# A change to a kernel

A Trainium2 kernel in raw Bass. Each change is traced through the code before it is run; then its result is given, and at the end why.

## The inputs

The reference program's inputs, by name, type and shape:

~~~text
x: float32 [6250, 256]
src: int32 [100000]
dst: int32 [100000]
L0_gnn_W: float32 [512, 256]
L0_gnn_b: float32 [256]
L0_mix_t: float32 [4]
L0_mix_w_qkv: float32 [256, 384]
L0_mix_mem_kv: float32 [2, 4, 32, 4]
L0_mix_w_out: float32 [128, 256]
L0_mix_b_out: float32 [256]
L0_mix_g_out: float32 [256]
L0_mix_g_pre: float32 [256]
L0_ffn_Wr: float32 [256, 8]
L0_ffn_br: float32 [8]
L0_ffn_ln_g: float32 [8, 256]
L0_ffn_ln_b: float32 [8, 256]
L0_ffn_W1: float32 [8, 256, 1024]
L0_ffn_b1: float32 [8, 1024]
L0_ffn_W2: float32 [8, 1024, 256]
L0_ffn_b2: float32 [8, 256]
~~~

## The kernel

This version passes the check below. Parts that the changes do not touch are left out, as marked.

~~~python
from contextlib import ExitStack
import concourse.bass as bass
from concourse import mybir
F32 = mybir.dt.float32
BF16 = mybir.dt.bfloat16
F32R = mybir.dt.float32r
I32 = mybir.dt.int32
U32 = mybir.dt.uint32
ALU = mybir.AluOpType
ACT = mybir.ActivationFunctionType
AX = mybir.AxisListType.X
ds = bass.ds
P = 128
N = 6250
D = 256
# ... lines 16 to 21 left out
EJ, EP = 7, EROWS // 7
NOWHERE = 1 << 20
QUAD = 4
# ... lines 25 to 39 left out
ACCW = D + 2
# ... lines 41 to 45 left out
EXPERTS, HIDDEN = 8, 1024
HC = HIDDEN // P
MT = 2 * P
# ... lines 49 to 65 left out
    def after(self, ins):
        self.count = self.count + 1
        ins.then_inc(self.sem, 1)
        self.eng.wait_ge(self.sem, self.count)
def until(eng, sem, value):
    if isinstance(value, int) and value <= 0:
        return
    eng.wait_ge(sem, value)
# ... lines 74 to 87 left out
def build_program(nc, x, src, dst, gnn_W, gnn_b, w_qkv, mem_kv, w_out, b_out, g_out, g_pre,
                  Wr, br, ln_g, ln_b, W1, b1, W2, b2, out):
    ctx = ExitStack()
    with ctx:
        def sb(name, shape, dt=F32):
            return ctx.enter_context(nc.sbuf_tensor(name, shape, dt))
        def shared(name, shape):
            with nc.sbuf_tensor(name + "_lent", shape, F32) as lent:
                pass
            return lent, sb(name, shape)
# ... lines 98 to 108 left out
        w1s = sb("w1s", [P, EXPERTS * DC * HIDDEN])
        w2s, w2s_r = shared("w2s", [P, EXPERTS * HC * D])
# ... lines 111 to 113 left out
        def lend(stage, n):
            at = taken[stage]
            taken[stage] += n
            assert taken[stage] <= EXPERTS * HC * D
            return (w1s if stage == "t" else w2s)[:, at:at + n]
        x_all = w1s[:, 0:NT * D].rearrange("p (t d) -> p t d", d=D)
        kv_all = w1s[:, 0:NT * KVW].rearrange("p (t w) -> p t w", w=KVW)
        xn_flat = lend("a", 6 * D)
        xn = [xn_flat[:, 2 * D * h:2 * D * (h + 1)].rearrange("p (t d) -> p t d", d=D) for h in range(LN_BUFS)]
        zs_flat = lend("a", 6 * D)
        zs = [zs_flat[:, 2 * D * h:2 * D * (h + 1)].rearrange("p (t d) -> p t d", d=D) for h in range(LN_BUFS)]
        xnT_flat = lend("a", 6 * D)
        xnT = [xnT_flat[:, 2 * D * h:2 * D * (h + 1)].rearrange("p (t d) -> p t d", d=D) for h in range(LN_BUFS)]
        w_neigh = lend("a", DC * D).rearrange("p (c d) -> p c d", c=DC)
        ring = w2s[:, RING_AT:RING_END]
        ring_rows = ring.rearrange("p (k w) -> p k w", w=ACCW)
        ed_flat = lend("t", EJ * 2 * P)
        ed = ed_flat.bitcast(I32).rearrange("p (j k e) -> p j k e", j=EJ, k=2)
        ed_f = ed_flat.rearrange("p (j k e) -> p j k e", j=EJ, k=2)
        steps_flat = lend("t", 2 * QUAD * P)
        steps_i = steps_flat.bitcast(I32).rearrange("p (c n) -> p c n", c=2)
        steps_f = steps_flat.rearrange("p (c n) -> p c n", c=2)
        thrL, thrF, Lr, has, turns_of, shift, delta, gap = (lend("t", NT) for _ in range(8))
        quads_flat = lend("t", 2 * NT)
        firstlast = lend("t", 2 * EJ)
# ... lines 139 to 144 left out
        G = sb("G", [P, 8, ACCW])
# ... lines 146 to 164 left out
        next_first = sort1[:, 26:27].bitcast(I32)
        QW = HC * D // SPLITS
        w2raw, w2hi, w2lo = (w2s[:, k * QW:(k + 1) * QW] for k in range(3))
        w2_parts = W2.rearrange("e (q c p) n -> e q p c n", q=SPLITS, p=P)
        ident = sb("ident", [P, P])
        iota = sb("iota", [P, P])
        before = sb("before", [P, P], BF16)
        ones_b = sb("ones_b", [P, P], BF16)
        xTs = sb("xTs", [P, D])
# ... lines 174 to 180 stand in the diff
        cnt = sb("cnt", [P, EXPERTS], BF16)
        used = [0]
        def tiny(n):
            used[0] += n
            assert used[0] <= 200
            return small[:, used[0] - n:used[0]]
        early = lend("b", 8 * HID)
        ek = early.rearrange("p (t d) -> p t d", t=8)
# ... lines 189 to 196 stand in the diff
        rows_i = rows_f.bitcast(I32)
# ... lines 198 to 204 stand in the diff
            n = RT * D
            return [v[:, k * n:(k + 1) * n].rearrange("p (t w) -> p t w", w=D) for k in range(2)]
        ub_first = [w2s[:, k * FIRST * D:(k + 1) * FIRST * D].rearrange("p (t w) -> p t w", w=D) for k in (0, 1)]
        ub_second = [v.rearrange("p (t w) -> p t w", w=D) for v in (G_rest, bacc)]
        ub_a, ub_b, ub_c = (ub(w2s[:, 2 * RT * D * k:2 * RT * D * (k + 1)]) for k in range(3))
        ub_of = [ub_first, ub_second, ub_b, ub_c] + [(ub_a, ub_b)[g % 2] for g in range(4, GROUPS)]
        xT6 = G_flat[:, 0:RT * D].rearrange("p (t w) -> p t w", w=D)
        squares = S_flat.bitcast(BF16)[:, 0:RT * D].rearrange("p (t w) -> p t w", w=D)
        moe_at = {"acc": 0, "w2s": 4 * RT * D}
        acc_r_flat = acc_r[:, :, :].rearrange("p t w -> p (t w)")
        def moe_room(n, where, flat):
            moe_at[where] += n
            assert moe_at[where] <= {"acc": NT * PAYW, "w2s": EXPERTS * HC * D}[where]
            return flat[:, moe_at[where] - n:moe_at[where]]
        def inacc(n, flat=acc_flat):
            return moe_room(n, "acc", flat)
        def inw2s(n):
# ... lines 222 to 228 stand in the diff
        w1_end = moe_at["acc"]
        hhi, hlo = (inw2s(HC * MT) for _ in range(2))
        b1c = [inacc(HC) for _ in range(2)]
        wid = [inacc(4).rearrange("p (j k) -> p j k", k=2) for _ in range(2)]
        nid = [inacc(2).bitcast(I32) for _ in range(2)]
        raw = [G_flat[:, k * 2 * MT:(k + 1) * 2 * MT] for k in range(2)]
# ... lines 235 to 241 stand in the diff
        iota8 = tiny(EXPERTS)
        padpos = tiny(EXPERTS)
        padpos_i = tiny(EXPERTS).bitcast(I32)
        idcol = tiny(NT)
        br_bc = tiny(EXPERTS)
        lng = tiny(EXPERTS * DC)
        lnb = tiny(EXPERTS * DC).rearrange("p (c e) -> p c e", c=DC)
        small2 = sb("small2", [P, 330])
        used2 = [0]
# ... lines 251 to 297 left out
        tile_table = tiny3(2)
        padrow = acc[:, NT, :]
        small4 = sb("small4", [P, 6 * RT * EXPERTS])
        oh1, oh2, wv, wt, rk, pp = (small4[:, k * RT * EXPERTS:(k + 1) * RT * EXPERTS].rearrange("p (t e) -> p t e", e=EXPERTS)
                                    for k in range(6))
        picked = sb("picked", [P, RT, EXPERTS], BF16)
        dcnt = sb("dcnt", [P, EXPERTS])
        bank = [ctx.enter_context(nc.psum_tensor(f"bank{i}", [P, 512], F32)) for i in range(8)]
        x_bank, z_bank = bank[0:LN_BUFS], bank[LN_BUFS:2 * LN_BUFS]
# ... lines 307 to 313 stand in the diff
            ctx_ready ctxT_mm ctxT_ready M2_mm M2_ready
            xb_in sb_in s_made qu_mm qu_evac q_sub q_exp q_ready qT_mm qT_sb o_mm o_evac o_nrm bu_ready bu_out u_out
            w1_in w2raw_in w2_split w2_out bf_mm bf_evac fold_done b1_mm late_free
            y_ready nrm_ready x1_ready ve_ready sd_done scale_ready pay_x xT_mm xT_ready
            lg_mm pick_ready e2_ready rank_mm pay_ready
            zero_set mtab_cnt padpos_ready mtab_ready mtab_mm moetab_set zrows
            pads_out xT2_mm xs_ready xe_free w1hi_ready w1_ready h_mm h_hi h_split l2_done ys_ready y_add""".split()
        s = {n: sem(n) for n in names}
        pair = {n: [sem(f"{n}{h}") for h in range(2)] for n in (
# ... lines 323 to 355 left out
        def expert_of(eng, t):
            return eng.value_load(moetab[0:1, ds(P + t, 1)], min_val=0, max_val=EXPERTS - 1)
        def w1_part(e, q):
            return w1s[:, ds(e * (DC * HIDDEN), DC * HIDDEN)].rearrange("p (k n) -> p k n", n=HIDDEN)[:, :, q * PART:(q + 1) * PART]
# ... lines 360 to 376 left out
        def split(eng, links, hi, lo, v):
            links.after(eng.tensor_copy(hi.bitcast(F32R), v))
            return eng.tensor_tensor(lo.bitcast(F32R), v, hi, ALU.subtract)
        def pad_rows(eng, e):
            r = eng.value_load(padpos_i[0:1, e:e + 1], min_val=0, max_val=PADROW - MT)
            eng.dma_start(bucket_d[ds(r, MT), :].rearrange("(j p) w -> p j w", p=P),
                          padrow.rearrange("p (o w) -> p o w", o=1).to_broadcast([P, 2, PAYW])).then_inc(s["pads_out"], 16)
# ... lines 384 to 387 left out
        def _(sp):
            def load_x(n):
                t0, nt = tiles_of(n)
                until(sp, x_in[n % X_AHEAD], 16 * (n // X_AHEAD))
# ... lines 392 to 426 left out
            def store_b(t):
                sp.wait_ge(s["bu_ready"], t + 1)
                sp.dma_start(bu_d[ds(t, 1), :, 0:D].rearrange("o p d -> (o p) d"), b_s).then_inc(s["bu_out"], 16)
            def io_b(t, first=False, last=False):
                if not last:
                    sp.wait_ge(s["qu_mm"], t + 1)
                    sp.dma_start(xTs[:, :], xnT_d[ds(t + 1, 1)].rearrange("o p d -> (o p) d")).then_inc(s["xb_in"], 16)
                sp.wait_ge(s["qu_evac"], t + 1)
                sp.dma_start(bu_d[ds(t, 1), :, D:2 * D].rearrange("o p d -> (o p) d"), u_s).then_inc(s["u_out"], 16)
# ... lines 436 to 438 left out
            def io_load(t, to, frm):
                io_b(t)
                sp.dma_start(to, frm).then_inc(s["w1_in"], 16)
            def w1_of(e):
                return (w1s[:, ds(e * (DC * HIDDEN), DC * HIDDEN)].rearrange("p (c n) -> p c n", c=DC),
                        W1[ds(e, 1)].rearrange("o (c p) n -> p (o c) n", p=P))
            def store_split(e, q, n):
                sp.wait_ge(s["w2_split"], n + 1)
                for k, frm in enumerate((w2hi, w2lo)):
                    at = ((q // 2 * 2 + k) * 2 + q % 2) * QW
                    sp.dma_start(w2_d[ds(e, 1), :, at:at + QW].rearrange("o p n -> (o p) n"), frm).then_inc(s["w2_out"], 16)
            def io_split(t, q):
# ... lines 451 to 457 left out
                sp.dma_start(w2raw.rearrange("p (c n) -> p c n", n=D),
                             w2_parts[ds(e, 1), q].rearrange("o p c n -> p (o c) n")).then_inc(s["w2raw_in"], 16)
# ... lines 460 to 480 left out
            sp.wait_ge(s["u_out"], 16 * NT)
            sp.wait_ge(s["bu_out"], 16 * NT)
            sp.wait_ge(s["acc_done"], TURNS)
            load_ub(2)
            load_ub(3)
            for g in range(GROUPS):
                t0, nt = GROUP_AT[g], GROUP_LEN[g]
                sp.wait_ge(s["x1_ready"], g + 1)
# ... lines 489 to 494 stand in the diff
                sp.dma_start(xe[h], bucket_d[ds(r, MT), :].rearrange("(j p) w -> p j w", p=P)).then_inc(pair["xe_in"][h], 16)
            def load_xes(turn):
                for h in range(2):
                    load_xe(2 * turn + h, h, turn)
            sp.wait_ge(s["moetab_set"], 1)
            for g in (EARLY_GROUP - 1, EARLY_GROUP):
                sp.wait_ge(pair["scattered"][g % 2], scattered_by(g))
            for t in range(3):
# ... lines 503 to 516 left out
        def _(pool):
# ... lines 518 to 520 left out
            iota_f(pcol, [[0, 1]], 0, 1)
# ... lines 522 to 605 left out
            def load_w2l(t, g):
                e = expert_of(pool, t)
# ... lines 608 to 611 left out
                pool.dma_start(w2l[g].bitcast(F32R), w2_d[ds(e, 1), :, g * n:(g + 1) * n].rearrange("o p n -> (o p) n")
# ... lines 613 to 619 left out
            def add_y(t, par, j):
                pool.wait_ge(s["ys_ready"], t + 1)
                until(pool, s["y_add"], 16 * (2 * t + j))
                stand_alone(pool, s["waits_passed"])
                pool.indirect_dma_start(out=out[:, :], out_offset=bass.IndirectOffsetOnAxis(ap=nid[par][:, j:j + 1], axis=0),
                                        in_=ys[par][:, j, :], in_offset=None, compute_op=ALU.add).then_inc(s["y_add"], 16)
            def moe(i, par):
                for g in range(2):
                    if in_range(i, -1):
                        add_y(i - 1, 1 - par, g)
# ... lines 630 to 637 left out
        def _(act):
# ... lines 639 to 644 left out
            def norm_x(to, t):
                return act.activation(to, x_all[:, t, :], ACT.Identity, scale=rstd[:, t:t + 1], bias=mean_var[:, t, 0:1])
            def unit_xn(n):
                t0, nt = tiles_of(n)
                act.wait_ge(s["ln_ready"], n + 1)
                until(act, s["xnT_mm"], n + 1 - LN_BUFS)
# ... lines 651 to 653 left out
            def unit_xnT(n):
# ... lines 655 to 657 left out
                until(act, s["z_mm"], n + 1 - LN_BUFS)
# ... lines 659 to 667 left out
            def zero_acc(n):
                w = 2 * PAYW
                return act.activation(acc_flat[:, n * w:(n + 1) * w], zero1.to_broadcast([P, w]), ACT.Copy)
# ... lines 671 to 692 left out
            with act.If(act.value_load(flag[0:1, 0:1], min_val=0, max_val=1) > 0):
# ... lines 694 to 696 left out
                def feed(row):
                    until(act, s["row_out"], 32 * row)
                    with nc.allow_non_contiguous_dma(reason="one edge per partition"):
                        act.dma_start(edge.rearrange("e (o k) -> e o k", o=1), kept_d[:, ds(row, 1), :].rearrange("k o e -> e o k")).then_inc(s["row_in"], 16)
# ... lines 701 to 718 left out
            act.wait_ge(s["rstd_ready"], 1)
            act.activation(r16[:, :], rstd1, ACT.Sqrt).then_inc(s["sd_ready"], 1)
            def late_weights():
                for to, frm in ((w_qu[:, :, HID:HID + D], gnn_W[0:D, :].rearrange("(c p) n -> p c n", p=P)),
                                (w_qu[:, :, 0:HID], w_qkv[:, 0:HID].rearrange("(c p) n -> p c n", p=P)),
                                (bg_bc[:, :], gnn_b.rearrange("(o d) -> o d", o=1).to_broadcast([P, D])),
                                (bo_bc[:, :], b_out.rearrange("(o d) -> o d", o=1).to_broadcast([P, D])),
                                (go_bc[:, :], g_out.rearrange("(o d) -> o d", o=1).to_broadcast([P, D])),
                                (br_bc, br.rearrange("(o d) -> o d", o=1).to_broadcast([P, EXPERTS])),
# ... lines 728 to 735 stand in the diff
                    for c in range(DC):
                        act.dma_start(lng.rearrange("p (e c) -> p e c", c=DC)[:, :, c:c + 1],
                                      ln_g[:, c * P:(c + 1) * P].rearrange("e (p o) -> p e o", o=1)).then_inc(s["weights_in"], 16)
                        yield
                        act.dma_start(lnb[:, c, :], ln_b[:, c * P:(c + 1) * P].rearrange("e p -> p e")).then_inc(s["weights_in"], 16)
                        yield
                    act.dma_start(mkT[:, :], mem_kv[0].rearrange("h d m -> m (h d)")).then_inc(s["weights_in"], 16)
                    yield
                    act.dma_start(mv1[:, 0:HID], mem_kv[1].rearrange("h d m -> m (h d)")).then_inc(s["weights_in"], 16)
                    yield
            def norm_a(t):
                until(act, s["xaT_mm"], t)
                norm_x(xr, t).then_inc(s["xa_norm"], 1)
            def copy_a(t):
                act.wait_ge(s["xaT_mm"], t + 1)
                until(act, s["kv_mm"], t)
                until(act, s["xa_out"], 16 * t)
                act.activation(xTs[:, :], bank[5][:, 0:D], ACT.Copy).then_inc(s["xa_ready"], 1)
            def kv(t):
                act.wait_ge(s["kv_mm"], t + 1)
                act.activation(kv_all[:, ds(t, 1), 0:2 * HID].rearrange("p o w -> p (o w)"), bank[4][:, 0:2 * HID], ACT.Copy,
                               scale=r16[:, ds(t, 1)]).then_inc(s["kv_act"], 1)
            norm_a(0)
            copy_a(0)
            act.wait_ge(s["rstd_ready"], 2)
            weights = late_weights()
# ... lines 762 to 786 left out
            def copy_qT(t):
                act.wait_ge(s["qT_mm"], t + 1)
                until(act, s["o_mm"], t)
# ... lines 790 to 795 left out
            def mix_and_fold(t):
# ... lines 797 to 800 left out
                w = w1s[:, ds(j * HIDDEN, HIDDEN)]
                act.activation(w, w, ACT.Copy, scale=lng[:, ds(j, 1)]).then_inc(s["fold_done"], 1)
# ... lines 803 to 832 left out
            def r_xT(g):
                nt = GROUP_LEN[g]
                until(act, s["lg_mm"], g)
# ... lines 836 to 862 left out
            e0 = expert_of(act, 0)
# ... lines 864 to 866 left out
            def moe(i, par):
                if in_range(i, 2):
                    e = expert_of(act, i + 2)
                if in_range(i, 1):
                    act.wait_ge(s["xs_ready"], i + 2)
                for q in range(MOE_PARTS):
                    n = MOE_PARTS * (i + 1) + q
                    if in_range(i, 1):
                        act.wait_ge(s["h_mm"], n + 1)
                        until(act, s["h_split"], n - 1)
                        for k in range(2):
                            g = act.activation(raw[q % 2][:, k * MT:(k + 1) * MT], bank[q][:, k * MT:(k + 1) * MT], ACT.Gelu,
                                               bias=b1c[1 - par][:, 2 * q + k:2 * q + k + 1])
# ... lines 880 to 884 left out
                    if in_range(i, 1):
                        act.wait_ge(s["act_links"], gelu_done)
                        until(act, s["l2_done"], n - MOE_PARTS + 1)
# ... lines 888 to 893 left out
        def _(dve):
            L = Links(dve, s["dve_links"])
            pads = ed[96:EP]
            dve.memset(zero1, 0.0).then_inc(s["zero_set"], 1)
            dve.memset(pads[:, :, 0, :], 0)
            dve.memset(pads[:, :, 1, :], NOWHERE)
            dve.memset(epad[0:1, 0:D], 0)
            dve.memset(epad[0:1, D:2 * D], NOWHERE)
            dve.memset(x_all[:, NT - 1, :], 0.0).then_inc(s["consts_dve"], 1)
            dve.memset(ones_b[:, :], 1.0)
# ... lines 904 to 910 stand in the diff
            for hd in range(HEADS):
                a = dve.memset(headmask[hd * HD:(hd + 1) * HD, hd * HD:(hd + 1) * HD], SCALE)
            L.after(a)
# ... lines 914 to 922 stand in the diff
                for tt in range(nt):
                    a = dve.bn_stats(bst6[:, 2 * (n % LN_BUFS) + tt, :], x_all[:, t0 + tt, :])
                L.after(a)
                stand_alone(dve, s["waits_passed"])
                for tt in range(nt):
                    a = dve.bn_aggr(mean_var[:, t0 + tt, :], bst6[:, 2 * (n % LN_BUFS) + tt, :])
                a.then_inc(s["var_ready"], 1)
            def scales(n):
                t0, nt = tiles_of(n)
# ... lines 932 to 960 left out
            def sort_edges():
# ... lines 962 to 969 left out
                SL.after(dve.tensor_scalar(tiles, tiles_i, float(NT), None, ALU.min))
                SL.after(dve.memset(hot, 0.0))
                def count(b):
                    SL.after(dve.tensor_scalar(steps_flat[0:EP, 0:EJ * P], tiles, iota[0:EP, ds(b, 1)], None, ALU.is_equal))
                    SL.after(dve.tensor_reduce(hot[0:EP, ds(b, 1)], steps_flat[0:EP, 0:EJ * P], AX, ALU.add))
# ... lines 975 to 979 left out
                SL.after(dve.tensor_tensor(base, cum, ranks, ALU.subtract))
                def sort_row(row):
                    dve.wait_ge(s["row_in"], 16 * (row + 1))
                    SL.after(dve.tensor_scalar(tile_i, edge[:, 1:2], 7, None, ALU.logical_shift_right))
                    SL.after(dve.tensor_scalar(tile_f, tile_i, float(NT), None, ALU.min))
                    dve.tensor_scalar(hot, iota[:, 0:BUCKETS], tile_f, None, ALU.is_equal).then_inc(s["row_hot"], 1)
# ... lines 986 to 991 left out
                    dve.tensor_scalar(at_i[:, 1:2], pos_f, float(EROWS * P), None, ALU.add).then_inc(s["row_pos"], 1)
# ... lines 993 to 1008 left out
            def step_counts():
# ... lines 1010 to 1014 left out
                L.after(dve.tensor_scalar(quads_i[:, NT:2 * NT], bank[7][:, 0:NT], float(QUAD - 1), None, ALU.add))
# ... lines 1016 to 1018 left out
                L.after(dve.tensor_tensor(turns_of, last, first, ALU.subtract))
                L.after(dve.tensor_tensor(turns_of, turns_of, has, ALU.mult))
                L.after(dve.tensor_tensor_scan(cend, ones49, turns_of, 0.0, ALU.mult, ALU.add))
                L.after(dve.tensor_tensor(shift, first, cend, ALU.subtract))
                L.after(dve.tensor_tensor(shift, shift, turns_of, ALU.add))
                L.after(dve.tensor_tensor(delta[:, 0:NT - 1], shift[:, 1:NT], shift[:, 0:NT - 1], ALU.subtract))
# ... lines 1025 to 1031 left out
                L.after(dve.tensor_scalar(qcol, qcol, float(QUADS - 1), None, ALU.min))
                dve.tensor_scalar(qcol_i, qcol, float(QUADS), None, ALU.add).then_inc(s["qcol_ready"], 1)
                dve.tensor_copy(slot_i, qcol)
                dve.tensor_scalar(d128, tcol, float(P), None, ALU.mult)
            def step_columns():
                first = quads_flat[:, 0:NT]
                dve.wait_ge(s["qcol_ready"], 1)
                dve.tensor_scalar(cols[:, 0:2], tcol, float(PAYW), None, ALU.mult)
# ... lines 1040 to 1042 left out
                dve.tensor_scalar(cols[:, 2:4], slot_i, float(QW_RING), None, ALU.mult)
# ... lines 1044 to 1048 left out
            def turned_src():
                to = srcT.rearrange("e (p j) -> e j p", j=EJ)
                dve.wait_ge(s["stepT_ready"], 1)
                for b, j0, j1 in ((6, 0, 4), (7, 4, EJ)):
                    a = dve.tensor_copy(to[:, j0:j1, :], bank[b][:, 0:(j1 - j0) * P].rearrange("e (j p) -> e j p", p=P)[:, :, 0:EP])
# ... lines 1054 to 1060 left out
            def local_dst():
                dve.wait_ge(s["steps_in"], 16 * 2)
                for c in range(2):
                    a = dve.tensor_scalar(steps_f[:, c, :], steps_i[:, c, :], d128[:, c:c + 1], None, ALU.subtract)
                a.then_inc(s["dstf_ready"], 1)
            def turned_dst():
                to = dstT.rearrange("e (j r) -> e r j", r=QUAD)
                dve.wait_ge(s["stepT_ready"], 3)
                for c, n in ((0, P), (1, TURN_COLS - P)):
                    a = dve.tensor_copy(to[:, :, c * P:c * P + n], bank[6 + c][:, 0:QUAD * P].rearrange("e (r j) -> e r j", r=QUAD)[:, :, 0:n])
# ... lines 1071 to 1096 left out
            dve.tensor_scalar(rstd1, rstd1, float(D), None, ALU.mult).then_inc(s["rstd_ready"], 1)
            dve.wait_ge(s["sd_ready"], 1)
# ... lines 1099 to 1101 left out
            dve.tensor_scalar(r16[:, :], r16[:, :], float(D) ** 0.5, None, ALU.mult).then_inc(s["rstd_ready"], 1)
            dve.wait_ge(s["tables_ready"], 4)
            def build_S(j):
                dve.tensor_tensor(S_of[j % DEPTH], iota[:, :].rearrange("p (o n) -> p o n", o=1).to_broadcast([P, QUAD, P]),
                                  dstT[:, QUAD * j:QUAD * (j + 1)].rearrange("p (g o) -> p g o", o=1).to_broadcast([P, QUAD, P]),
                                  ALU.is_equal).then_inc(s["s_built"], 1)
            places = {}
            def turn(j):
# ... lines 1110 to 1115 left out
                until(dve, s["acc_done"], j)
                to = acc_flat[:, ds(places[j], ACCW)]
                dve.tensor_tensor(to, to, bank[j % DEPTH][:, 0:ACCW], ALU.add).then_inc(s["acc_done"], 1)
                if j + DEPTH < TURNS:
                    build_S(j + DEPTH)
            for j in range(DEPTH):
                build_S(j)
            dve.memset(kmax, -3e38)
            z_stored(dve)
            dve.memset(ring_rows[:, :, D:ACCW], 1.0).then_inc(s["consts_dve"], 1)
            def late_weights():
                dve.wait_ge(s["weights_in"], 16 * (N_WEIGHTS - DC - 1))
                for c in range(DC):
# ... lines 1129 to 1144 stand in the diff
                dve.wait_ge(s["kv_act"], t + 1)
# ... lines 1146 to 1153 stand in the diff
                if i in late:
                    late[i]()
                for j in mine[1:]:
                    turn(j)
                kmax_tile(i)
            kmax_tile(NT - 1, TAIL)
            dve.memset(kv_all[:, :, 2 * HID:KVW], 1.0)
            dve.wait_ge(s["kmaxT"], 1)
            dve.tensor_reduce(km1, bank[6][:, 0:P], AX, ALU.max)
            L.after(dve.tensor_reduce(km2, kmem, AX, ALU.max))
            L.after(dve.tensor_tensor(km1, km1, km2, ALU.max))
            dve.tensor_copy(kmaxb, km1.to_broadcast([P, HID])).then_inc(s["km_ready"], 1)
            dve.wait_ge(s["kmaxrowT"], 1)
            L.after(dve.tensor_copy(kmaxrow, bank[6][:, 0:P]))
            dve.tensor_tensor(mkT[:, :], mkT[:, :], kmaxrow[0:MEM], ALU.subtract).then_inc(s["kmaxrow_ready"], 1)
            def sub_k(g, nt=8, rows=P):
                until(dve, s["ctx_mm"], g + 0)
                dve.wait_ge(s["kv_act"], NT)
                dve.tensor_tensor(ek[0:rows, 0:nt, :], kv_all[0:rows, ds(8 * g, nt), 0:HID],
                                  kmaxrow[0:rows].rearrange("p (o d) -> p o d", o=1).to_broadcast([rows, nt, HID]),
                                  ALU.subtract).then_inc(s["ek_sub"], 1)
# ... lines 1175 to 1187 left out
            def heads(v):
                return v.rearrange("p (h o) -> p h o", o=1).to_broadcast([P, HEADS, HD])
            def b_q1(t):
                dve.wait_ge(s["qu_mm"], t + 1)
                L.after(dve.tensor_scalar(q_s, bank[4][:, 0:HID], r16[:, ds(t, 1)], None, ALU.mult))
                L.after(dve.tensor_reduce(qm, q4, AX, ALU.max))
                dve.tensor_tensor(q4, q4, heads(qm), ALU.subtract).then_inc(s["q_sub"], 1)
                until(dve, s["u_out"], 16 * t)
# ... lines 1196 to 1204 left out
            def b_o2(t):
                dve.wait_ge(s["o_nrm"], t + 1)
                dve.wait_ge(s["s_made"], t + 1)
                until(dve, s["bu_out"], 16 * t)
                L.after(dve.tensor_scalar(rnB, nrmB, TINY, None, ALU.max))
                L.after(dve.reciprocal(rnB, rnB))
                L.after(dve.scalar_tensor_tensor(out=o_s, in0=o_s, scalar=rnB, in1=go_bc[:, :], op0=ALU.mult, op1=ALU.mult))
                dve.tensor_tensor(b_s, o_s, sB[:, :], ALU.add).then_inc(s["bu_ready"], 1)
            def b_fold(e, n):
                dve.wait_ge(s["bf_mm"], 2 * e + n + 1)
                c = bacc[0:EXPERTS, n * 512:(n + 1) * 512]
                dve.scalar_tensor_tensor(out=c, in0=bank[5][0:EXPERTS, :], scalar=ident[0:EXPERTS, ds(e, 1)],
                                         in1=c, op0=ALU.mult, op1=ALU.add).then_inc(s["bf_evac"], 1)
            def split_w2(n):
                dve.wait_ge(s["w2raw_in"], 16 * (n + 1))
                until(dve, s["w2_out"], 32 * n)
                split(dve, L, w2hi, w2lo, w2raw).then_inc(s["w2_split"], 1)
            for t in range(NT):
# ... lines 1223 to 1235 left out
                if 0 <= f < 2 * EXPERTS:
                    until(dve, s["bf_evac"], f)
# ... lines 1238 to 1288 left out
            def r_pick(g):
                nt, tail = GROUP_LEN[g], g == GROUPS - 1
                dve.wait_ge(s["lg_mm"], g + 1)
                L.after(dve.tensor_tensor(lg[:, 0:nt, :], bank[6][:, 0:nt * EXPERTS].rearrange("p (t e) -> p t e", e=EXPERTS),
                                          ratio[:, 0:nt].rearrange("p (t o) -> p t o", o=1).to_broadcast([P, nt, EXPERTS]), ALU.mult))
                L.after(dve.tensor_tensor(lg[:, 0:nt, :], lg[:, 0:nt, :],
                                          br_bc.rearrange("p (o e) -> p o e", o=1).to_broadcast([P, nt, EXPERTS]), ALU.add))
# ... lines 1296 to 1304 left out
                i8 = iota8.rearrange("p (o e) -> p o e", o=1).to_broadcast([P, nt, EXPERTS])
                dve.tensor_tensor(oh1[:, 0:nt, :], i8, ixf[:, 0:nt, 0:1].to_broadcast([P, nt, EXPERTS]), ALU.is_equal)
                L.after(dve.tensor_tensor(oh2[:, 0:nt, :], i8, ixf[:, 0:nt, 1:2].to_broadcast([P, nt, EXPERTS]), ALU.is_equal))
# ... lines 1308 to 1312 left out
                dve.tensor_tensor(dl[:, 0:nt], mx[:, 0:nt, 1], mx[:, 0:nt, 0], ALU.subtract).then_inc(s["pick_ready"], 1)
            def r_place(g):
# ... lines 1315 to 1319 left out
                L.after(dve.tensor_tensor(rk[:, 0:nt, :], bank[5][:, 0:nt * EXPERTS].rearrange("p (t e) -> p t e", e=EXPERTS),
                                          eoff.rearrange("p (o e) -> p o e", o=1).to_broadcast([P, nt, EXPERTS]), ALU.add))
# ... lines 1322 to 1331 left out
                def per_row(v):
                    return v[:, 0:nt].rearrange("p (t o) -> p t o", o=1).to_broadcast([P, nt, EXPERTS])
# ... lines 1334 to 1342 left out
            dve.tensor_scalar(padrow[:, ID_AT:ID_AT + 1], pcol, float(NT * P), None, ALU.add).then_inc(s["late_free"], 1)
            cf, ntf, ce = (rk[:, k, :] for k in range(3))
            ci, dl8, j8 = pp[:, 0, :].bitcast(I32), pp[:, 1, :], pp[:, 2, :]
            def whole_tiles(counts, rounded):
                L.after(dve.tensor_scalar(ci, counts, float(rounded), None, ALU.add))
                L.after(dve.tensor_scalar(ci, ci, 8, None, ALU.logical_shift_right))
                L.after(dve.tensor_copy(ntf, ci))
            def rows_of_tiles(rc, ec):
                L.after(dve.scalar_tensor_tensor(out=j8, in0=ce, scalar=pcol, in1=dl8, op0=ALU.is_le, op1=ALU.mult, accum_out=rc))
                L.after(dve.scalar_tensor_tensor(out=j8, in0=ce, scalar=pcol, in1=ones49[:, 0:EXPERTS], op0=ALU.is_le, op1=ALU.mult, accum_out=ec))
                L.after(dve.scalar_tensor_tensor(out=rc, in0=pcol, scalar=float(MT), in1=rc, op0=ALU.mult, op1=ALU.add))
            def early_tiles():
# ... lines 1355 to 1359 left out
                L.after(dve.tensor_tensor_scan(ce, ones49[:, 0:EXPERTS], ntf, 0.0, ALU.mult, ALU.add))
                L.after(dve.tensor_tensor(dl8, ce, ntf, ALU.subtract))
                L.after(dve.tensor_scalar(dl8, dl8, float(EARLY), None, ALU.min))
                L.after(dve.scalar_tensor_tensor(out=early_of[:, 0:EXPERTS], in0=ce, scalar=float(EARLY), in1=dl8, op0=ALU.min, op1=ALU.subtract))
                L.after(dve.tensor_scalar(dl8, ntf, -float(MT), float(CAP), ALU.mult, ALU.add))
                rows_of_tiles(rc, ec)
                dve.tensor_scalar(tile_table[:, 0:1], rc, float(PADROW), None, ALU.min)
                dve.tensor_scalar(tile_table[:, 1:2], ec, float(EXPERTS - 1), None, ALU.min).then_inc(s["mtab_ready"], 1)
            def early_set():
# ... lines 1369 to 1378 stand in the diff
                L.after(dve.tensor_copy(cf, bank[5][:, 64:64 + EXPERTS]))
                dve.tensor_tensor(padpos_i, padpos, cf, ALU.add).then_inc(s["padpos_ready"], 1)
                whole_tiles(cf, MT - 1)
                L.after(dve.tensor_tensor(dl8, ntf, early_of[:, 1:EXPERTS + 1], ALU.subtract))
                L.after(dve.tensor_scalar(dl8, dl8, -float(MT), float(CAP), ALU.mult, ALU.add))
                L.after(dve.tensor_tensor(ntf, ntf, early_of[:, 0:EXPERTS], ALU.subtract))
                L.after(dve.tensor_tensor_scan(ce, ones49[:, 0:EXPERTS], ntf, float(EARLY), ALU.mult, ALU.add))
                rows_of_tiles(rc, ec)
                L.after(dve.scalar_tensor_tensor(out=rc, in0=early_of[:, 0:1], scalar=float(MT), in1=rc, op0=ALU.mult, op1=ALU.add))
                dve.tensor_scalar(tile_table[:, 0:1], rc, -float(EARLY * MT), float(PADROW), ALU.add, ALU.min)
                dve.tensor_scalar(tile_table[:, 1:2], ec, float(EXPERTS - 1), None, ALU.min).then_inc(s["mtab_ready"], 1)
# ... lines 1390 to 1393 left out
            def first_weights(t, q, e):
                dve.wait_ge(s["w1hi_ready"], MOE_PARTS * t + q + 1)
                cols = slice(q * PART, (q + 1) * PART)
                dve.tensor_tensor(w1lo[:, :, cols].bitcast(F32R), w1_part(e, q), w1hi[:, :, cols], ALU.subtract).then_inc(s["w1_ready"], 1)
            def turned(t, par, e):
                dve.wait_ge(s["xT2_mm"], t + 1)
                until(dve, s["h_mm"], MOE_PARTS * (t - 1))
                L.after(dve.tensor_copy(xhi[par].bitcast(F32R), bank[4][:, :]))
                dve.tensor_copy(b1c[par], b1T[:, ds(e * HC, HC)])
                dve.tensor_tensor(xlo[par].bitcast(F32R), bank[4][:, :], xhi[par], ALU.subtract).then_inc(s["xs_ready"], 1)
            def take_rows(t, par, e):
# ... lines 1405 to 1416 stand in the diff
                    e_rows = expert_of(dve, i + 1)
                if in_range(i, -1):
                    weigh(i - 1, 1 - par)
                if in_range(i, 1):
                    if in_range(i, -1):
                        dve.wait_ge(s["ys_ready"], i)
                    take_rows(i + 1, 1 - par, e_rows)
                if in_range(i, 2):
                    e = expert_of(dve, i + 2)
                for q in range(MOE_PARTS):
                    if in_range(i, 2):
                        first_weights(i + 2, q, e)
                    if in_range(i, 1):
                        dve.wait_ge(s["h_hi"], MOE_PARTS * (i + 1) + q + 1)
                        cols = slice(q * 2 * MT, (q + 1) * 2 * MT)
                        dve.tensor_tensor(hlo[:, cols].bitcast(F32R), raw[q % 2], hhi[:, cols], ALU.subtract).then_inc(s["h_split"], 1)
                    if q == 1 and in_range(i, 2):
                        turned(i + 2, par, e)
# ... lines 1435 to 1449 left out
            dve.wait_ge(s["fold_done"], 2 * EXPERTS)
            for g in (W1_FREE - 1, W1_FREE):
                dve.wait_ge(pair["scattered"][g % 2], scattered_by(g))
            e0 = expert_of(dve, 0)
            for q in range(MOE_PARTS):
                first_weights(0, q, e0)
            r_place(GROUPS - 1)
            turned(0, 0, e0)
# ... lines 1458 to 1463 stand in the diff
            weigh(MOE_TILES - 1, 1)
        @block.tensor
        def _(pe):
            pe.wait_ge(s["consts_dve"], 2)
            def turn_unit(n):
                nt = tiles_of(n)[1]
                h = n % LN_BUFS
                pe.wait_ge(s["xn_ready"], n + 1)
                until(pe, s["xnT_ready"], n + 1 - LN_BUFS)
# ... lines 1473 to 1544 left out
            def turn(j):
# ... lines 1546 to 1556 left out
                until(pe, s["acc_done"], j + 1 - DEPTH)
                for k in range(QUAD):
                    rows = ring[:, k * ACCW:(RING - 1) * QW_RING + (k + 1) * ACCW]
                    m = pe.matmul(bank[j % DEPTH][:, 0:ACCW], S_of[j % DEPTH][:, k, :], rows[:, ds(bases[j], ACCW)],
# ... lines 1561 to 1564 left out
            def turn_a(t):
                pe.wait_ge(s["xa_norm"], t + 1)
                until(pe, s["xa_ready"], t)
# ... lines 1568 to 1570 left out
            def kv(t):
                pe.wait_ge(s["xa_ready"], t + 1)
                until(pe, s["kv_act"], t)
# ... lines 1574 to 1594 left out
            pe.matmul(bank[5][:, 0:HID + 2], mkT[:, :], mv1[:, :], start=True, stop=False, skip_group_check=True)
            def ctx_mm(g, nt=8, rows=P, last=False):
# ... lines 1597 to 1599 left out
                for j in range(nt):
                    m = pe.matmul(bank[5][:, 0:HID + 2], ek[0:rows, j, :],
                                  kv_all[0:rows, ds(8 * g + j, 1), HID:KVW].rearrange("p o w -> p (o w)"),
                                  start=False, stop=last, skip_group_check=True)
# ... lines 1604 to 1616 left out
            pe.wait_ge(s["qu_weights"], 1)
            def qu(t):
                pe.wait_ge(s["xb_in"], 16 * (t + 1))
                until(pe, s["qu_evac"], t)
# ... lines 1621 to 1626 left out
            def mix_out(t):
                pe.wait_ge(s["qT_sb"], t + 1)
                until(pe, s["o_evac"], t)
                pe.matmul(bank[7][:, 0:D], qT_s, M2[:, :], start=True, stop=True).then_inc(s["o_mm"], 1)
            def bfold(e, n):
                until(pe, s["bf_evac"], 2 * e + n)
                for c in range(DC):
                    m = pe.matmul(bank[5][0:EXPERTS, :], lnb[:, c, :], w1s[:, ds((e * DC + c) * HIDDEN + n * 512, 512)],
                                  start=(c == 0), stop=(c == DC - 1))
                m.then_inc(s["bf_mm"], 1)
            for t in range(NT):
# ... lines 1638 to 1650 left out
                if f == 2 * EXPERTS:
                    pe.wait_ge(s["bf_evac"], 2 * EXPERTS)
                    for c in range(HC):
                        m = pe.matmul(bank[5][:, c * EXPERTS:(c + 1) * EXPERTS], bacc[0:EXPERTS, c * P:(c + 1) * P], ident[0:EXPERTS, 0:EXPERTS],
# ... lines 1655 to 1680 left out
            def r_rank(g):
                pe.wait_ge(s["pick_ready"], g + 1)
                for tt in range(GROUP_LEN[g]):
                    to = bank[5][:, tt * EXPERTS:(tt + 1) * EXPERTS]
                    pe.matmul(to, before[:, :], picked[:, tt, :], start=True, stop=False)
                    for b in range(tt):
                        pe.matmul(to, ones_b[:, :], picked[:, b, :], start=False, stop=False)
                    m = pe.matmul(to, ones_b[:, :], cnt[:, :], start=False, stop=True)
                m.then_inc(s["rank_mm"], 1)
                follow()
            def counts_mm(groups, to):
                pe.wait_ge(s["pay_ready"], groups)
                pe.matmul(to, ones_b[:, :], cnt[:, :], start=True, stop=True).then_inc(s["mtab_cnt"], 1)
            def table_mm(n, to):
                pe.wait_ge(s["mtab_ready"], n)
                for k in range(2):
                    m = pe.matmul(to[0:1, k * P:(k + 1) * P], tile_table[:, k:k + 1], ident[:, :], start=True, stop=True)
# ... lines 1698 to 1707 left out
            def turn_x(t, par, turn):
                pe.wait_ge(pair["xe_in"][par], 16 * (turn + 1))
                until(pe, s["xs_ready"], t)
                for c in range(DC):
                    for j in range(2):
                        m = pe.transpose(bank[4][:, c * MT + j * P:c * MT + (j + 1) * P], xe[par][:, j, c * P:(c + 1) * P], ident[:, :])
                m.then_inc(s["xT2_mm"], 1)
            def layer1(t, par, q):
# ... lines 1716 to 1719 left out
                until(pe, s["h_hi"], n - MOE_PARTS + 1)
                for half in range(2):
                    c = 2 * q + half
                    to = bank[q][:, half * MT:(half + 1) * MT]
                    for k in range(DC):
                        hi, lo = (v[:, k, c * P:(c + 1) * P].bitcast(F32R) for v in (w1hi, w1lo))
                        x_hi, x_lo = (v[par][:, k * MT:(k + 1) * MT].bitcast(F32R) for v in (xhi, xlo))
                        pe.matmul(to, hi, x_hi, start=(k == 0), stop=False)
                        pe.matmul(to, hi, x_lo, start=False, stop=False)
                        m = pe.matmul(to, lo, x_hi, start=False, stop=(k == DC - 1))
                m.then_inc(s["h_mm"], 1)
            def layer2(t, par, q, e):
                n = MOE_PARTS * t + q
# ... lines 1733 to 1741 stand in the diff
                for c in (2 * q, 2 * q + 1):
                    at = c % (HC // 2) * D
# ... lines 1744 to 1750 stand in the diff
            def moe(i, par):
                if in_range(i, 0):
                    e = expert_of(pe, i)
                for q in range(MOE_PARTS):
                    if in_range(i, 1):
                        layer1(i + 1, 1 - par, q)
                    if in_range(i, 0):
                        layer2(i, par, q, e)
                    if q == 1 and in_range(i, 2):
                        turn_x(i + 2, par, turn_of(i + 2, par))
            def turn_of(t, par):
                return (t - par) // 2 if isinstance(t, int) else turns[0] + 1
            turns = [0]
            def two(turn):
                turns[0] = turn
# ... lines 1766 to 1772 stand in the diff
                pe.matmul(bank[7][:, :], before[:, :], ones_b[:, :].rearrange("p (o n) -> p o n", o=1).to_broadcast([P, 4, P]),
                          start=True, stop=True)
            moe(-1, 1)
            counts_mm(GROUPS, bank[5][:, 64:64 + EXPERTS])
            moe(0, 0)
            table_mm(2, bank[5][:, P:3 * P])
            moe(1, 1)
            for turn in range(1, EARLY // 2 - 1):
                two(turn)
            pe.wait_ge(s["moetab_set"], 2)
# ... lines 1783 to 1789 stand in the diff
Z_POOL = 9
ZEROS_FIRST = 12
LATE_AT = 26
FOLD_AT = 10
COUNT = 255
AFTER_FOLD = FOLD_AT + 2 * EXPERTS
B_FIRST = TURNS - 1 - 3 * NT
CTX_FIRST = B_FIRST - 6
A_EVERY = (NT - 1) // (2 * (NT - 1) - CTX_FIRST)
# ... lines 1799 to 1801 left out
def kernel(**inputs):
    import numpy as _np
    import concourse.bacc as _bacc
# ... lines 1805 to 1816 left out
~~~

## The check

Each version is built for the chip and then run in the instruction-level simulator with its race detector on. The run must end, and the outputs must be finite and agree with the reference within bounds. A version can fail by a data race, a semaphore race, a deadlock, NaN or inf, wrong values, a read of memory that it has not written, or a refusal by the build. The simulator fills memory that was never written with NaN and refuses most reads of bytes that still belong to an earlier tile. The race detector takes semaphore waits and drains, with what follows from them, as order. Queue order serves between TensorE's matmuls and transposes, except in the row-tile case below; on another engine it does not order a compute instruction's write after an earlier compute instruction's read, whatever the distance. It also counts as data races, when nothing orders them, two engines on one PSUM bank and 32-partition quadrant, reads included; two matmuls from different row tiles of one tiling mode into one bank and quadrant; and two Pool instructions in which different Q7 cores both read or both write the same 16 partitions, the cores being counted from each operand's start partition. A wait on an engine's compute instruction covers its earlier compute instructions. Most reads of SBUF or PSUM bytes last written under another tensor's name are refused, padding included.

## Change 1, to the kernel above

~~~diff
--- before.py
+++ after.py
@@ -174,7 +174,6 @@
         mean_var = sb("mean_var", [P, NT, 2])
         r16 = sb("r16", [P, NT])
         rdeg = sb("rdeg", [P, NT])
-        brows = sb("brows", [P, D], BF16)
         b1T = sb("b1T", [P, EXPERTS * HC])
         small = sb("small", [P, 200])
         Wr_s = sb("Wr_s", [P, DC, EXPERTS])
@@ -189,8 +188,6 @@
         cmpb = early[:, 0:14 * 32].bitcast(BF16).rearrange("p (j d) -> p j d", j=14)
         q_s, qT_s = early[:, 0:HID], early[:, HID:2 * HID]
         o_s, b_s, u_s = (early[:, k * D:(k + 1) * D] for k in (1, 2, 3))
-        bres = lend("b", D)
-        b2s = lend("b", D)
         w_qu = lend("b", DC * (HID + D)).rearrange("p (c n) -> p c n", c=DC)
         bg_bc, bo_bc, go_bc, M2, sB = (lend("b", D) for _ in range(5))
         rows_f = lend("b", 4 * 2 * P)[0:1, :]
@@ -198,7 +195,6 @@
         place_at, base_at, need_at, free_at = (2 * P * k for k in range(4))
         epad = rows_f[:, 0:2 * D].bitcast(I32)
         sqj = lend("b", D)
-        bsplit = lend("b", D // 2).bitcast(BF16)
         bacc = lend("b", HIDDEN)
         mv1 = lend("b", HID + 2)[0:MEM]
         def ub(v):
@@ -222,7 +218,8 @@
             return moe_room(n, "w2s", w2s_r)
         PART = HIDDEN // MOE_PARTS
         moetab = inacc(2 * P)[0:1, :].bitcast(I32)
-        sel = inacc(EXPERTS * P // 2).bitcast(BF16).rearrange("p (e n) -> p e n", n=P)
+        wb = inacc(2 * D).rearrange("p (j d) -> p j d", j=2)
+        b2_bc = w2s[:, 0:EXPERTS * D]
         xe = [inacc(2 * PAYW).rearrange("p (j w) -> p j w", w=PAYW) for _ in range(2)]
         xhi, xlo = ([inw2s(DC * MT) for _ in range(2)] for _ in range(2))
         w1hi, w1lo = (inacc(DC * HIDDEN, acc_r_flat).rearrange("p (k n) -> p k n", n=HIDDEN) for _ in range(2))
@@ -235,7 +232,6 @@
         ys = [G_flat[:, 4 * MT + k * 2 * D:4 * MT + (k + 1) * 2 * D].rearrange("p (j d) -> p j d", d=D) for k in range(2)]
         w2l = [inw2s(HC * D) for _ in range(2)]
         pcol = tiny(1)
-        pm = tiny(1)
         gpre = tiny(DC)
         svals = tiny(2)
         eoff = tiny(EXPERTS)
@@ -307,7 +303,7 @@
         names = """consts_pool consts_dve kv_weights_in kv_weights acc_zeroed weights_in neigh_in dve_links act_links sort_links edges_written edges_in
             unsorted_mm unsorted_ready edges_kept row_in row_hot row_rank row_pos row_out bases_mm edges_in_again
             var_ready ln_sd ln_ready xn_ready xnT_mm xnT_ready z_mm z_ready z_copied
-            sd_ready rstd_ready sel_ready qu_weights
+            sd_ready rstd_ready b2_in qu_weights
             cmp_ready counts_ready srcf_ready qcol_ready cols_ready steps_in dstf_ready stepT_ready tables_ready
             quads_in s_built p_ready acc_done waits_passed
             xa_norm xaT_mm xa_ready xa_out kv_mm kv_act kv_dve kmaxT km_ready kmaxrowT kmaxrow_ready mk_exp ek_sub ek_exp ctx_mm
@@ -489,6 +485,7 @@
                 sp.dma_start(out_t[:, t0:t0 + nt, :], acc[:, t0:t0 + nt, 0:D]).then_inc(pair["x1_out"][g % 2], 16)
                 if 2 <= g <= GROUPS - 3:
                     load_ub(g + 2)
+            sp.dma_start(b2_bc, b2.rearrange("(o e) d -> o (e d)", o=1).to_broadcast([P, EXPERTS * D])).then_inc(s["b2_in"], 16)
             def load_xe(t, h, turn):
                 r = sp.value_load(moetab[0:1, ds(t, 1)], min_val=0, max_val=PADROW)
                 until(sp, s["xe_free"], t - 1)
@@ -728,8 +725,7 @@
                                 (w_outs, w_out[:, :]),
                                 (kmem, mem_kv[0].rearrange("h d m -> (h d) m")),
                                 (Wr_s[:, :, :], Wr.rearrange("(c p) n -> p c n", p=P)),
-                                (bacc[0:EXPERTS, :], b1[:, :]),
-                                (b2s[0:EXPERTS, :], b2[:, :])):
+                                (bacc[0:EXPERTS, :], b1[:, :])):
                     act.dma_start(to, frm).then_inc(s["weights_in"], 16)
                     yield
                 with nc.allow_non_contiguous_dma(reason="small parameters, transposed once"):
@@ -904,7 +900,6 @@
             dve.memset(ones49, 1.0)
             dve.memset(eps_ln, EPS_LN)
             dve.memset(cnt[:, :], 0.0)
-            dve.memset(brows[:, :], 0.0)
             dve.memset(mv1[:, HID:HID + 2], 1.0)
             dve.memset(headmask, 0.0)
             L.after(dve.memset(delta[:, NT - 1:NT], float(EROWS)))
@@ -914,9 +909,6 @@
             dve.wait_ge(s["consts_pool"], 1)
             dve.tensor_scalar(ident[:, :], iota[:, :], pcol, None, ALU.is_equal).then_inc(s["consts_dve"], 1)
             dve.tensor_scalar(before[:, :], iota[:, :], pcol, None, ALU.is_gt)
-            for k in range(3):
-                a = dve.tensor_scalar(pm[32 * k:32 * k + 32], pcol[32 * k:32 * k + 32], -32.0 * k, None, ALU.add)
-            L.after(a)
             def stats(n):
                 t0, nt = tiles_of(n)
                 dve.wait_ge(x_in[n % X_AHEAD], 16 * (n // X_AHEAD + 1))
@@ -1129,16 +1121,7 @@
                     a = dve.tensor_scalar(w_qu[:, c, 0:HID], w_qu[:, c, 0:HID], gpre[:, c:c + 1], None, ALU.mult)
                 a.then_inc(s["qu_weights"], 1)
             def out_weights():
-                dve.tensor_scalar(go_bc[:, :], go_bc[:, :], float(D) ** 0.5, None, ALU.mult)
-                L.after(dve.tensor_copy(bres[0:EXPERTS, :], b2s[0:EXPERTS, :]))
-            def bias_rows(k):
-                to = brows[32 * k:32 * k + EXPERTS, :]
-                L.after(dve.tensor_copy(brows[0:EXPERTS, :] if k == 0 else bsplit[0:EXPERTS, :], bres[0:EXPERTS, :]))
-                part_k = brows[0:EXPERTS, :] if k == 0 else bsplit[0:EXPERTS, :]
-                if k:
-                    dve.tensor_copy(to, part_k)
-                if k < 2:
-                    L.after(dve.tensor_tensor(bres[0:EXPERTS, :], bres[0:EXPERTS, :], part_k, ALU.subtract))
+                L.after(dve.tensor_scalar(go_bc[:, :], go_bc[:, :], float(D) ** 0.5, None, ALU.mult))
             dve.wait_ge(s["acc_zeroed"], 1)
             dve.tensor_copy(acc[:, 0:NT, ID_AT:ID_AT + 1].rearrange("p t o -> p (t o)"), idcol)
             def kmax_tile(t, rows=P):
@@ -1146,8 +1129,7 @@
                 until(dve, s["kv_dve"], t)
                 dve.tensor_tensor(kmax[0:rows], kv_all[0:rows, ds(t, 1), 0:HID].rearrange("p o w -> p (o w)"), kmax[0:rows],
                                   ALU.max).then_inc(s["kv_dve"], 1)
-            late = {LATE_AT: late_weights, LATE_AT + 1: out_weights, LATE_AT + 2: lambda: bias_rows(0),
-                    LATE_AT + 3: lambda: bias_rows(1), LATE_AT + 4: lambda: bias_rows(2)}
+            late = {LATE_AT: late_weights, LATE_AT + 1: out_weights}
             for i in range(NT - 1):
                 mine = turns_of_a(i)
                 turn(mine[0])
@@ -1369,10 +1351,6 @@
                 dve.wait_ge(s["mtab_mm"], 1)
                 dve.wait_ge(pair["scattered"][0], scattered_by(0))
                 dve.tensor_copy(moetab[0:1, :], bank[4][0:1, D:D + 2 * P]).then_inc(s["moetab_set"], 1)
-                L.after(dve.memset(sel[:, :, :], 0.0))
-                for e in range(EXPERTS):
-                    a = dve.tensor_scalar(sel[0:96, e, :], pm[0:96].to_broadcast([96, P]), float(e), None, ALU.is_equal)
-                a.then_inc(s["sel_ready"], 1)
             def last_tiles():
                 rc, ec = ss6[:, 0:1], ss6[:, 1:2]
                 dve.wait_ge(s["mtab_cnt"], 2)
@@ -1405,12 +1383,18 @@
                 dve.tensor_copy(wid[par][:, :, 0:1], xe[par][:, :, ds(W_AT + e, 1)])
                 dve.tensor_copy(wid[par][:, :, 1:2], xe[par][:, :, ID_AT:ID_AT + 1]).then_inc(s["xe_free"], 1)
             def weigh(t, par):
+                e = expert_of(dve, t)
+                until(dve, s["ys_ready"], t)
+                for j in range(2):
+                    a = dve.tensor_scalar(wb[:, j, :], b2_bc[:, ds(e * D, D)], wid[par][:, j, 0:1], None, ALU.mult)
+                L.after(a)
                 dve.wait_ge(s["l2_done"], MOE_PARTS * (t + 1))
                 dve.wait_ge(s["xe_free"], t + 1)
                 until(dve, s["y_add"], 32 * (t - 1))
                 dve.tensor_copy(nid[par].rearrange("p (j o) -> p j o", o=1), wid[par][:, :, 1:2])
                 for j in range(2):
-                    a = dve.tensor_scalar(ys[par][:, j, :], bank[6 + par][:, j * D:(j + 1) * D], wid[par][:, j, 0:1], None, ALU.mult)
+                    a = dve.scalar_tensor_tensor(out=ys[par][:, j, :], in0=bank[6 + par][:, j * D:(j + 1) * D], scalar=wid[par][:, j, 0:1],
+                                                 in1=wb[:, j, :], op0=ALU.mult, op1=ALU.add)
                 a.then_inc(s["ys_ready"], 1)
             def moe(i, par):
                 if in_range(i, 1):
@@ -1458,6 +1442,7 @@
             moe(-1, 1)
             last_tiles()
             moe(0, 0)
+            dve.wait_ge(s["b2_in"], 16)
             moe(1, 1)
             last_set()
             moe_tiles(dve, L, moe)
@@ -1733,9 +1718,6 @@
                 to = [bank[6 + par][:, j * D:(j + 1) * D] for j in range(2)]
                 if q == 0:
                     until(pe, s["ys_ready"], t - 1)
-                    pe.matmul(bank[6 + par][:, :], sel[:, ds(e, 1), :].rearrange("p o n -> p (o n)"),
-                              brows[:, :].rearrange("p (o d) -> p o d", o=1).to_broadcast([P, 2, D]), start=True, stop=False,
-                              skip_group_check=True)
                 pe.wait_ge(s["h_split"], n + 1)
                 if q % 2 == 0:
                     pe.wait_ge(pair["w2l_in"][q // 2], 16 * (t + 1))
@@ -1744,7 +1726,7 @@
                     w_hi, w_lo = (w2l[q // 2][:, k * (HC * D // 2) + at:k * (HC * D // 2) + at + D].bitcast(F32R) for k in range(2))
                     for j in range(2):
                         hi, lo = (v[:, c * MT + j * P:c * MT + (j + 1) * P].bitcast(F32R) for v in (hhi, hlo))
-                        pe.matmul(to[j], hi, w_hi, start=False, stop=False, skip_group_check=True)
+                        pe.matmul(to[j], hi, w_hi, start=(c == 0 and j == 0), stop=False, skip_group_check=True)
                         pe.matmul(to[j], hi, w_lo, start=False, stop=False, skip_group_check=True)
                         m = pe.matmul(to[j], lo, w_hi, start=False, stop=(c == HC - 1), skip_group_check=True)
                 m.then_inc(s["l2_done"], 1)
@@ -1766,7 +1748,6 @@
                 moe(2 * turn, 0)
                 moe(2 * turn + 1, 1)
             pe.wait_ge(s["moetab_set"], 1)
-            pe.wait_ge(s["sel_ready"], 1)
             turn_x(0, 0, 0)
             r_rank(GROUPS - 1)
             for _ in range(WARM):
@@ -1783,7 +1764,7 @@
             repeat(pe, None, two, EARLY // 2 - 1, MOE_TILES // 2 - 1)
             moe(MOE_TILES - 2, 0)
             moe(MOE_TILES - 1, 1)
-N_WEIGHTS = 20
+N_WEIGHTS = 19
 LN_SORT = 11
 LN_WEIGHTS = 13
 LN_STEPS = 18
~~~

### Trace

1. The diff, in order.
- `brows` [P, D] BF16 goes. `bres`, `b2s` and `bsplit` (256+256+128 = 640 columns) leave stage "b", so later "b" buffers move down by 640.
- `sel` (512 columns of acc) becomes `wb` (2*D = 512 columns). `b2_bc = w2s[:, 0:2048]` is new.
- `pm` goes; semaphore `sel_ready` becomes `b2_in`.
- SP gains one broadcast DMA of `b2` after the group loop.
- ACT loses the `b2s` DMA; `N_WEIGHTS` goes 20 to 19.
- DVE loses the `brows` memset, `pm`, `bias_rows` and the `sel` build. `weigh` gains an expert load, a wait, two `tensor_scalar` and a fused multiply-add. A `b2_in` wait precedes `moe(1, 1)`.
- PE loses the bias matmul and the `sel_ready` wait; `start` becomes `(c == 0 and j == 0)`.

2. PSUM in layer2. `to[0]` and `to[1]` are the two 256-column halves of `bank[6 + par]`. At q=0, c=0, j=0 the first matmul has start=True. The Trainium skill's PSUM page says this clears the bits over the whole 2 KiB bank in the written quadrants; M=128 covers all four. At j=1 the first matmul has start=False, finds clear bits and overwrites; all others add. At c=1 to 7 nothing clears again. Bits left by the WARM matmuls in bank 7 are cleared too. `until(pe, s["ys_ready"], t - 1)` still guards the bank against the reads of tile t-2. The sums are sound.

3. Arithmetic. Before: w*(y+b2). Now: `in0*scalar + wb`, with wb = b2*w and the same `wid[par][:, j, 0:1]`. The same value results apart from rounding. Operands: one PSUM tensor, one SBUF tensor, a [P,1] SBUF scalar, and SBUF output, all fp32. That is legal on VectorE.

4. Does the new read of `wid` precede its guard? `dve.wait_ge(s["xe_free"], t + 1)` now stands after the two `tensor_scalar`. `take_rows(t)` runs in moe(t-1), and `weigh(t-1)` in moe(t). `until(dve, s["ys_ready"], t)` waits for the last op of `weigh(t-1)`, later in DVE order than `take_rows(t)`, so its copies are covered. For t=0 the wait is skipped, but `take_rows(0)` in moe(-1, 1) is followed by the `L.after` calls of `last_tiles()`. For the last tile, `weigh(MOE_TILES-2)` supplies the increment.

5. `wb` has one copy. Its next write must follow the earlier fused read. The increment on the last fused op of `weigh(t-1)` brings ys_ready to t, and the same `until` waits for it: t=1 waits 1, t=2 waits 2. Write to read inside one weigh is ordered by `L.after(a)`, which covers j=0 as well. Overwriting `wid` two tiles later follows `dve.wait_ge(s["ys_ready"], i)`.

6. `wb` occupies acc columns 256 to 767, exactly the old `sel`. DVE wrote `sel` there earlier, after `scattered_by(0)`; `wb` is first written in moe(1, 1), later on the same engine. Later `inacc` offsets do not move. It is written and read under acc.

7. `b2_bc` bytes. The w2s_r total is 4*RT*D + 2048 + 4096 + 4096 = 4*RT*D + 10240 against 16384. The assertion allows RT up to 6, and RT=6 fills it exactly, starting at 6144. The new columns 0 to 2047 are then clear of every w2s_r write and keep the name w2s. They lie inside `ub_a` (0 to 3071). Could somebody still read `ub_a`? For g=4, `load_ub(6)` refills `ub_a` right after `x1_ready` 5, so x1_ready already means that group's buffer is free. The new DMA follows the x1_ready wait of the last group, and that group's own load must have landed first.

8. Source `(o e) d -> o (e d)` gives [1, 2048], broadcast to [128, 2048], matching the destination. Slice `ds(e * D, D)` ends at 2048 for e=7. `dve.wait_ge(s["b2_in"], 16)` precedes `weigh(0)`, since moe(0, 0) has no tile -1. One DMA alone feeds the semaphore. Its issue depends only on x1_ready, so no cycle forms.

9. The 640-column shift. `ub_first` ends at 2*FIRST*D and the ring must end before `load_ub(2)` and `load_ub(3)`, which wait for `acc_done`. That suggests the ring lies low and "b" above it; RING_AT and `taken` are left out. `bacc` serves group 1 as `ub_second` and may move across the border of the two `w2l` buffers. Any `w2l` load first reads moetab through `expert_of(pool, t)`, which follows the early groups' counts, hence probably group 1. The exact waits are left out; no printed line contradicts it.

10. Counts of weights_in. ACT's generator printed 11+4+2 = 17 DMAs, now 16. The DVE wait 16*(N_WEIGHTS - DC - 1) was 17*16 and becomes 16*16. It still names all of them. How the generator is advanced is left out.

11. Removed waits. The `pm` `L.after` covered `ident` and `before`; the stats' `L.after(a)` follows at once and PE's use of `before` comes after later DVE semaphores. `sel_ready` on PE is behind `moetab_set`, which remains, and guarded only sel itself and `brows`. In `early_set` the sel `L.after` also followed the moetab copy: is `e0 = expert_of(dve, 0)` still ordered after it? Before e0 come waits on `scattered` for W1_FREE-1 and W1_FREE. Such a scatter follows DVE's payload; if early_set precedes that payload, or any later r_pick with its `L.after`, the copy is covered. The place of the early_set call is left out, so this remains a possible race, not a shown one.

12. `expert_of(dve, t)` in weigh. weigh(1) runs after `last_set()`. Could entry P+1 have been replaced? PE reads entry EARLY-2 after `moetab_set` 2 and the passing code used it to pick the bias, so early entries survive. DVE already loads e_rows before weigh in that moe, so `early_set`'s write of the table is ordered there. PE's unused `e` is harmless.

13. Links inside the runtime loop: `weigh` adds one `L.after` per tile to the one in `turned`. `moe_tiles(dve, L, moe)` receives L; how it counts links is left out. The body already carries links, so a further one is probably counted likewise.

14. Weighing. Printed lines order each new access. The riskiest is `wb` reuse with the early `wid` read, closed by `until(dve, s["ys_ready"], t)`. What remains is the lost wait after the moetab copy and the moved "b" buffers, both resting on unprinted lines. A pass is the forecast; a data race is the next likeliest result.

Verdict before the run: it passes the check (chance of passing: 76 in 100).

### Result

The version passed the check. It also gave the right result on a Trainium2 chip.

## Why change 1 passed

A near version failed with a data race:

~~~text
RaceCondition: Single-core race (core 0)
WRITE(acc_lent) without proper synchronization with prior op READ(acc_lent) which is DVE instruction #3069, but this WRITE is only synchronized with DVE instructions through #3067.
Prior Instruction I-14756 : DVE TensorScalarPtr out=[dt.float32@G_set+1024:[[2064, 128], [1, 256]]] in=[dt.float32@bank6_set:[[512, 128], [1, 256]], dt.float32@acc_lent_set+5944:[[13300, 128], [1, 1]], dt.float32@acc_lent_set+256:[[13300, 128], [1, 256]]] op0=AluOpType.mult reverse0=False op1=AluOpType.add reverse1=False apply_transpose=False is_tensor_scalar_addr=False is_scalar_tensor_tensor=True is_tensor_tensor_scan=False negate_second_output=False 
[cut]
~~~

From that version to this one:

~~~diff
--- before.py
+++ after.py
@@ -1385,4 +1385,5 @@
             def weigh(t, par):
                 e = expert_of(dve, t)
+                until(dve, s["ys_ready"], t)
                 for j in range(2):
                     a = dve.tensor_scalar(wb[:, j, :], b2_bc[:, ds(e * D, D)], wid[par][:, j, 0:1], None, ALU.mult)
~~~

The place most easily broken is the single buffer `wb`. Both parities of `weigh` write it before any wait of their own in the near version, while the previous tile's fused ops may still be reading it. Here `until(dve, s["ys_ready"], t)` waits for the increment on the last fused op of `weigh(t-1)`, and that covers both reads.

The message names a read of `acc_lent_set+256` and `bank6`, with `G_set+1024` as the output. That is the j=0 fused op with parity 0. The unordered write is not printed; likely it is the next `wb[:, 0, :]`. #3067 is likely the second `tensor_scalar`, the one `L.after(a)` waits for, with the `nid` copy between it and #3069.

In most tiles `dve.wait_ge(s["ys_ready"], i)` before `take_rows` already gives the order. It stands under `in_range(i, 1)`, which `moe(MOE_TILES - 1, 1)` would not meet. So `weigh(MOE_TILES - 2, 0)` is followed by `weigh(MOE_TILES - 1, 1)` without it. The parity in the message fits that pair, though the body of `in_range` is not printed.

The deciding rule is the checker's: outside TensorE, queue order does not order a compute instruction's write after an earlier compute instruction's read. The near version on a chip: not run.

The trace in hindsight. The forecast was right. Step 5 decided it, by tying the reuse of `wb` to `until(dve, s["ys_ready"], t)`. Its 10240 columns, its 6144 start and the 640 columns that leave stage "b" recount correctly. Step 1 is wrong on one point, which step 9's "640-column shift" repeats: not every later "b" buffer moves down by 640. `bsplit` was lent after `sqj`, so `w_qu` to `sqj` move by 512 (`bres` and `b2s`), and only `bacc` and `mv1` move by 640. The forecast did not rest on this. Step 5 did not single out the last tile, where the older `ys_ready` wait is likely absent.

Steps 9, 10, 11 and 13 rested on left-out lines: the ring and `w2l` waits, how the generator is advanced, the place of the `early_set` call, and how `moe_tiles` counts links. The simulator pass settles these doubts for the checker. The chip run gave the right result.

To carry over. When a change adds one scratch buffer shared by both parities of a software-pipelined loop, check that a wait on the previous tile's last reader precedes the next write in every trip, the peeled last one included, where a conditional wait may drop out.
